# A change to a kernel

A Trainium2 kernel in raw Bass. Each change is traced through the code before it is run; then its result is given, and at the end why.

## The inputs

From the reference program:

~~~python
kernel_name = 'mk_dlrm_tower_d1_rec_r8_f29b60'
~~~

The reference program's inputs, by name, type and shape:

~~~text
r_dense_features: float32 [2048, 128]
ids: int32 [2048, 26]
tbl_0: float32 [1000, 128]
tbl_1: float32 [125000, 128]
tbl_2: float32 [12500, 128]
tbl_3: float32 [1250, 128]
tbl_4: float32 [12500, 128]
tbl_5: float32 [1000, 128]
tbl_6: float32 [1250, 128]
tbl_7: float32 [1000, 128]
tbl_8: float32 [1000, 128]
tbl_9: float32 [1000, 128]
tbl_10: float32 [12500, 128]
tbl_11: float32 [1000, 128]
tbl_12: float32 [1250, 128]
tbl_13: float32 [1250, 128]
tbl_14: float32 [1250, 128]
tbl_15: float32 [1000, 128]
tbl_16: float32 [1000, 128]
tbl_17: float32 [12500, 128]
tbl_18: float32 [1250, 128]
tbl_19: float32 [1250, 128]
tbl_20: float32 [1000, 128]
tbl_21: float32 [1000, 128]
tbl_22: float32 [1250, 128]
tbl_23: float32 [1000, 128]
tbl_24: float32 [1250, 128]
tbl_25: float32 [12500, 128]
W_top1: float32 [607, 512]
b_top1: float32 [512]
W_top2: float32 [512, 256]
b_top2: float32 [256]
W_top3: float32 [256, 1]
~~~

## The kernel

This version passes the check below.

~~~python
from contextlib import ExitStack
import numpy as np
import concourse.bass as bass
from concourse import mybir
F32 = mybir.dt.float32
F32R = mybir.dt.float32r
F16 = mybir.dt.float16
I32 = mybir.dt.int32
ALU = mybir.AluOpType
ACT = mybir.ActivationFunctionType
P = 128
TABLES = 26
N = TABLES + 1
B = 2048
HOT_ROWS = 1000
HOT = 8
ROWS = [1000, 125000, 12500, 1250, 12500, 1000, 1250, 1000, 1000, 1000, 12500, 1000, 1250, 1250, 1250, 1000, 1000,
        12500, 1250, 1250, 1000, 1000, 1250, 1000, 1250, 12500]
HOT_TABLES = [f for f in range(TABLES) if ROWS[f] == HOT_ROWS][:HOT]
GATHERED_TABLES = [f for f in range(TABLES) if f not in HOT_TABLES]
GATHERED = len(GATHERED_TABLES)
FEATURES = [0] + [1 + f for f in GATHERED_TABLES + HOT_TABLES]
HOT_FEATURE = 1 + GATHERED
HOT_P = 125
HOT_STEPS = HOT_ROWS // HOT_P
HALF_STEPS = HOT_STEPS // 2
LOOKUPS = 2 * HOT
TILE_COUNT = B // P
GROUP = 256
GROUPS = B // GROUP
TILES = GROUP // P
SLOTS = 2 * TILES
HALF = N // 2
UNITS = HALF + 1
CHUNKS = 3
UNIT_P = UNITS * N // CHUNKS
H1, H2 = 512, 256
H1_CHUNKS, H2_CHUNKS = H1 // P, H2 // P
BLOCK = 4
BLOCK_COLS = BLOCK * N
TILE_BLOCKS = P // BLOCK
GROUP_BLOCKS = GROUP // BLOCK
BANK_BLOCKS = 512 // BLOCK_COLS
ROUND_BLOCKS = BANK_BLOCKS
TILE_ROUNDS = TILE_BLOCKS // ROUND_BLOCKS
ROUNDS = TILES * TILE_ROUNDS
PER_BANK = 4
TILE_BANKS = -(-HOT_FEATURE // PER_BANK)
TRANSPOSE_USES = TILES * TILE_BANKS
MLP_USES = H1_CHUNKS + H2_CHUNKS + 1
STEPS = [
    "B0 G0 Q0 G1 H0 G2 Q1 H1 G3 Q2 H2 G4 H3 Q3 G5 H4 S0 W0 Q4 G6 H5 M0 W1 G7 M1 H6 W2 M2 M3 H7".split(),
    "G0 M4 G1 M5 Q0 G2 H8 M6 G3 H9 Q1 G4 H10 W5 Q2 H11 G5 H12 Q3 G6 H13 W3 Q4 H14 H15 G7 W4".split(),
]
LAST_STEPS = [
    "G0 Q0 G1 Q1 G2 Q2 G3 Q3 G4 Q4 G5 G6 G7".split(),
    "G0 G1 S0 G2 G3 G4 G5 G6 G7 M0 M1 M2 M3 M4 M5 M6".split(),
]
FIRST_STEPS = "H0 H1 H2 Q0 H3 H4 H5 Q1 H6 H7 H8 Q2 H9 H10 H11 Q3 H12 H13 Q4 H14 H15".split()
WIDE = 32
def dlrm_tower(nc, dense, ids, hot_ids, row_numbers, tables, w1_dense, w1_again, w1_units, b1, w2, b2, w3, identity, late_rows, bounce, y):
    ctx = ExitStack()
    with ctx:
        def sb(name, shape, dtype):
            return ctx.enter_context(nc.sbuf_tensor(name, shape, dtype))
        def ps(name, shape):
            return ctx.enter_context(nc.psum_tensor(name, shape, F32))
        def sem(name):
            return ctx.enter_context(nc.semaphore(name))
        identity_sb = sb("identity_sb", [P, P], F32)
        late_sb = sb("late_sb", [P, HALF], I32)
        w1d_sb = sb("w1d_sb", [P, H1], F32)
        w1u_hi = sb("w1u_hi", [UNIT_P, CHUNKS, H1], F32R)
        w1u_lo = sb("w1u_lo", [UNIT_P, CHUNKS, H1], F32R)
        w2_hi = sb("w2_hi", [P, H1_CHUNKS, H2], F32R)
        w2_lo = sb("w2_lo", [P, H1_CHUNKS, H2], F32R)
        w3_sb = sb("w3_sb", [P, H2_CHUNKS], F32)
        b1_sb = sb("b1_sb", [P, H1_CHUNKS], F32)
        b2_sb = sb("b2_sb", [P, H2_CHUNKS], F32)
        ids_sb = sb("ids_sb", [P, SLOTS, TABLES], I32)
        rows = sb("rows", [P, TILES, HOT_FEATURE, P], F32)
        hot_ids_sb = sb("hot_ids_sb", [P, B], F16)
        selector = sb("selector", [P, HOT], F16)
        row_numbers_sb = sb("row_numbers_sb", [HOT_P, HOT_STEPS], F32)
        table_hi = sb("table_hi", [HOT_P, HOT, HOT_STEPS, P], F32R)
        table_lo = sb("table_lo", [HOT_P, HOT, HOT_STEPS, P], F32R)
        one_hot = sb("one_hot", [HOT_P, 2, HALF_STEPS, GROUP], F32R)
        embed_t = sb("embed_t", [P, SLOTS, P, WIDE], F32)
        units = sb("units", [P, 2, UNITS, GROUP_BLOCKS], F32)
        packed_hi = sb("packed_hi", [UNIT_P, CHUNKS, GROUP], F32R)
        packed_lo = sb("packed_lo", [UNIT_P, CHUNKS, GROUP], F32R)
        hidden1_hi = sb("hidden1_hi", [P, H1_CHUNKS, GROUP], F32R)
        hidden1_lo = sb("hidden1_lo", [P, H1_CHUNKS, GROUP], F32R)
        scratch = sb("scratch", [P, 4, GROUP], F32)
        y_sb = sb("y_sb", [P, TILE_COUNT], F32)
        packed_raw = scratch[0:UNIT_P, 0:CHUNKS, :]
        hidden1_raw = scratch[:, 0:2, :]
        last_packed_raw = rows[0:UNIT_P, 0, 0:2 * CHUNKS, :].rearrange("p (c x) d -> p c (x d)", c=CHUNKS)
        hidden2 = scratch[:, 2:4, :]
        y_rows = scratch[0:TILE_COUNT, 0, 0:P]
        raw_tables = []
        for k in range(HOT):
            place = embed_t[0:HOT_P, TILES:SLOTS].rearrange("p t b f -> p (t b f)")
            at = place[:, k * HOT_STEPS * P:(k + 1) * HOT_STEPS * P]
            raw_tables.append(at.rearrange("p (j d) -> p j d", d=P))
        landing = [scratch[:, 0:2, :].rearrange("p c b -> p (c b)"), scratch[:, 2:4, :].rearrange("p c b -> p (c b)"),
                   units[:, 1].rearrange("p k q -> p (k q)")[:, 0:H1]]
        w1a_sb = landing[2]
        transpose_ps = ps("transpose_ps", [P, 2, PER_BANK, P])
        gram_ps = ps("gram_ps", [P, 2, 512])
        hot_ids_ps = ps("hot_ids_ps", [P, 512])
        hot_ps = ps("hot_ps", [P, 512])
        mlp_ps = ps("mlp_ps", [P, 2, 512])
        weights_loaded = sem("weights_loaded")
        pieces_loaded = sem("pieces_loaded")
        const_loaded = sem("const_loaded")
        late_loaded = sem("late_loaded")
        ids_loaded = [sem(f"ids_loaded{i}") for i in range(SLOTS)]
        gathered = [[sem(f"gathered{i}_{u}") for u in range(TILE_BANKS)] for i in range(TILES)]
        dense_loaded = [sem(f"dense_loaded{i}") for i in range(TILES)]
        raw_loaded = [sem(f"raw_loaded{k}") for k in range(HOT)]
        hi_split = sem("hi_split")
        lo_split = sem("lo_split")
        hot_ids_zeroed = sem("hot_ids_zeroed")
        hot_ids_loaded = sem("hot_ids_loaded")
        selector_ready = sem("selector_ready")
        hot_ids_ready = sem("hot_ids_ready")
        one_hot_ready = sem("one_hot_ready")
        hot_ready = sem("hot_ready")
        hot_copied = sem("hot_copied")
        padding_zeroed = sem("padding_zeroed")
        weights_hi = sem("weights_hi")
        weights_lo = sem("weights_lo")
        w1_summed = sem("w1_summed")
        gathers_begun = sem("gathers_begun")
        rounds_begun = sem("rounds_begun")
        transposed = sem("transposed")
        embed_copied = sem("embed_copied")
        gram_ready = sem("gram_ready")
        late_copied = sem("late_copied")
        early_copied = sem("early_copied")
        units_stored = sem("units_stored")
        units_packed = sem("units_packed")
        units_hi = sem("units_hi")
        units_lo = sem("units_lo")
        hidden1_split = sem("hidden1_split")
        mlp_ready = sem("mlp_ready")
        mlp_copied = sem("mlp_copied")
        y_stored = sem("y_stored")
        pieces = [(landing[c][0:UNIT_P], w1u_hi[:, c, :], w1u_lo[:, c, :]) for c in range(CHUNKS)]
        pieces.append((scratch[:, :, :], w2_hi[:, :, :], w2_lo[:, :, :]))
        def features(u):
            return range(PER_BANK * u, min(HOT_FEATURE, PER_BANK * (u + 1)))
        def gathers(u):
            return [f for f in features(u) if f > 0]
        def gram_slot(i):
            return gram_ps[:, i % 2, 0:BANK_BLOCKS * BLOCK_COLS].rearrange("p (q s m) -> p q s m", s=BLOCK, m=N)
        def unit_slot(buf, s, r, first, last):
            at = units[32 * s:32 * s + 32, buf, first:last, r * ROUND_BLOCKS:(r + 1) * ROUND_BLOCKS]
            return at.rearrange("p k q -> p q k")
        block = ctx.enter_context(nc.Block())
        @block.sync
        def _(sp):
            def load_ids(t, slot):
                sp.dma_start(ids_sb[:, slot, :], ids[bass.ds(t * P, P), :]).then_inc(ids_loaded[slot], 16)
            def load_dense(t, t2):
                sp.dma_start(rows[:, t2, 0, :], dense[bass.ds(t * P, P), :]).then_inc(dense_loaded[t2], 16)
            def load_hot_table(k):
                sp.dma_start(raw_tables[k], tables[HOT_TABLES[k]].rearrange("(p j) d -> p j d", p=HOT_P)).then_inc(
                    raw_loaded[k], 16)
            def pack(g, buf, landing):
                sp.wait_ge(early_copied, ROUNDS * (g + 1))
                for s in range(BLOCK):
                    sp.dma_start(bounce.rearrange("(n k) (s q) -> s n k q", n=N, s=BLOCK)[s],
                                 units[32 * s:32 * s + N, buf, :, :]).then_inc(units_stored, 16)
                sp.wait_ge(units_stored, 16 * BLOCK * (g + 1))
                sp.dma_start(landing, bounce.rearrange("(p c) b -> p c b", c=CHUNKS)).then_inc(units_packed, 16)
            def group(g, buf, loads=(True, True), last_weights=False, landing=packed_raw):
                for t2 in range(TILES):
                    if loads[0]:
                        sp.wait_ge(transposed, TRANSPOSE_USES * g + TILE_BANKS * (t2 + 1))
                        load_dense(TILES * (g + 1) + t2, t2)
                    if loads[1]:
                        load_ids(TILES * (g + 2) + t2, buf * TILES + t2)
                if last_weights:
                    sp.wait_ge(weights_lo, CHUNKS)
                    sp.dma_start(scratch[:, :, :], w2.rearrange("(c p) h -> p c h", p=P)).then_inc(weights_loaded, 16)
                    sp.dma_start(w1a_sb, w1_again).then_inc(weights_loaded, 16)
                pack(g, buf, landing)
            load_ids(0, 0)
            sp.dma_start(identity_sb[:, :], identity).then_inc(const_loaded, 16)
            sp.dma_start(row_numbers_sb[:, :], row_numbers).then_inc(const_loaded, 16)
            load_hot_table(0)
            load_hot_table(1)
            for slot in range(1, SLOTS):
                load_ids(slot, slot)
            for t2 in range(TILES):
                load_dense(t2, t2)
            sp.dma_start(late_sb[:, :], late_rows).then_inc(late_loaded, 16)
            for k in range(2, HOT):
                load_hot_table(k)
            for c in range(CHUNKS):
                sp.dma_start(pieces[c][0], w1_units.rearrange("(p c) h -> c p h", c=CHUNKS)[c]).then_inc(pieces_loaded, 16)
            sp.dma_start(w1d_sb[:, :], w1_dense).then_inc(weights_loaded, 16)
            sp.dma_start(b1_sb[:, :], b1).then_inc(weights_loaded, 16)
            sp.dma_start(b2_sb[:, :], b2).then_inc(weights_loaded, 16)
            sp.dma_start(w3_sb[:, :], w3).then_inc(weights_loaded, 16)
            group(0, 0, last_weights=True)
            group(1, 1)
            with sp.Fori(1, GROUPS // 2 - 1) as i:
                group(2 * i, 0)
                group(2 * i + 1, 1)
            group(GROUPS - 2, 0, loads=(True, False))
            sp.wait_ge(units_packed, 16 * (GROUPS - 1))
            group(GROUPS - 1, 1, loads=(False, False), landing=last_packed_raw)
            sp.wait_ge(mlp_copied, MLP_USES * GROUPS + 2)
            sp.dma_start(y.rearrange("(t p) c -> t (p c)", p=P), y_rows).then_inc(y_stored, 16)
            sp.wait_ge(y_stored, 16)
        @block.gpsimd
        def _(pool):
            def gather(i, slot, first):
                t2 = slot % TILES
                pool.wait_ge(ids_loaded[slot], 16 * (i + 1))
                if not first:
                    pool.sem_inc(gathers_begun, 1)
                for u in range(TILE_BANKS):
                    if not first:
                        pool.wait_ge(transposed, TILE_BANKS * (SLOTS * i + slot - TILES) + u + 1)
                        pool.sem_inc(gathers_begun, 1)
                    for f in gathers(u):
                        table = GATHERED_TABLES[f - 1]
                        nc.gpsimd.indirect_dma_start(
                            rows[:, t2, f, :], None, tables[table],
                            bass.IndirectOffsetOnAxis(ids_sb[:, slot, table:table + 1], 0)).then_inc(gathered[t2][u], 16)
            pool.wait_ge(hot_ids_zeroed, 1)
            nc.gpsimd.dma_start(hot_ids_sb[0:HOT, :], hot_ids).then_inc(hot_ids_loaded, 16)
            for slot in range(SLOTS):
                gather(0, slot, slot < TILES)
            with pool.Fori(1, TILE_COUNT // SLOTS) as i:
                for slot in range(SLOTS):
                    gather(i, slot, False)
        def next_tile(g, buf, t2):
            return (g, buf, 1) if t2 == 0 else (g + 1, 1 - buf, 0)
        @block.scalar
        def _(act):
            def embed_copy(g, buf, t2, u):
                use = t2 * TILE_BANKS + u
                act.wait_ge(transposed, TRANSPOSE_USES * g + use + 1)
                f = features(u)
                out = embed_t[:, buf * TILES + t2, :, f[0]:f[-1] + 1].rearrange("p b n -> p n b")
                nc.scalar.copy(out, transpose_ps[:, use % 2, 0:len(f), :]).then_inc(embed_copied, 1)
            def mlp_copy(g, buf, m):
                act.wait_ge(mlp_ready, MLP_USES * g + m + 1)
                src = mlp_ps[:, m % 2, 0:GROUP]
                if m < H1_CHUNKS:
                    if m >= 2:
                        act.wait_ge(hidden1_split, H1_CHUNKS * g + m - 1)
                    nc.scalar.activation(hidden1_raw[:, m % 2, :], src, ACT.Relu, bias=b1_sb[:, m:m + 1])
                    nc.scalar.activation(hidden1_hi[:, m, :], src, ACT.Relu, bias=b1_sb[:, m:m + 1]).then_inc(mlp_copied, 1)
                elif m < H1_CHUNKS + H2_CHUNKS:
                    c = m - H1_CHUNKS
                    nc.scalar.activation(hidden2[:, c, :].rearrange("p (q s) -> p s q", s=BLOCK),
                                         src.rearrange("p (s q) -> p s q", s=BLOCK),
                                         ACT.Relu, bias=b2_sb[:, c:c + 1]).then_inc(mlp_copied, 1)
                else:
                    nc.scalar.copy(y_sb[:, bass.ds(g * TILES, TILES)], src[:, 0:TILES]).then_inc(mlp_copied, 1)
            def units_upper(g, landing=packed_raw):
                act.wait_ge(units_packed, 16 * (g + 1))
                nc.scalar.copy(packed_hi[:, :, :], landing).then_inc(units_hi, 1)
            def late_columns(g, buf, r):
                act.wait_ge(gram_ready, ROUNDS * g + r + 1)
                for s in range(BLOCK):
                    last = nc.scalar.copy(unit_slot(buf, s, r, 0, UNITS), gram_slot(r)[32 * s:32 * s + 32, :, s, HALF:N])
                last.then_inc(late_copied, 1)
            def hot_copy(g, k, buf):
                act.wait_ge(hot_ready, LOOKUPS * g + 2 * (k + 1))
                out = embed_t[:, buf * TILES:(buf + 1) * TILES, :, HOT_FEATURE + k]
                nc.scalar.copy(out, hot_ps[:, 0:GROUP].rearrange("p (t b) -> p t b", t=TILES)).then_inc(hot_copied, 1)
            def group(g, buf, steps, mlp_before=True):
                for t2 in range(TILES):
                    for step, n in [(x[0], int(x[1:])) for x in steps[t2]]:
                        if step == "G":
                            late_columns(g, buf, t2 * TILE_ROUNDS + n)
                        elif step == "Q":
                            embed_copy(*next_tile(g, buf, t2), n)
                        elif step == "H" and n % 2 == 1:
                            hot_copy(g + 1, n // 2, 1 - buf)
                        elif step == "S" and mlp_before:
                            units_upper(g - 1)
                        elif step == "M" and mlp_before:
                            mlp_copy(g - 1, 1 - buf, n)
                        elif step == "W" and not mlp_before and n < len(pieces):
                            weights_upper(n)
            act.sem_inc(mlp_copied, 1)
            def split_hi(k):
                act.wait_ge(raw_loaded[k], 16)
                nc.scalar.copy(table_hi[:, k], raw_tables[k]).then_inc(hi_split, 1)
            def weights_upper(n):
                if n < CHUNKS:
                    act.wait_ge(pieces_loaded, 16 * CHUNKS)
                else:
                    act.wait_ge(weights_loaded, 16 * 6)
                loaded, hi, _ = pieces[n]
                nc.scalar.copy(hi, loaded).then_inc(weights_hi, 1)
            split_hi(0)
            for step, n in [(x[0], int(x[1:])) for x in FIRST_STEPS]:
                if step == "H" and n % 2 == 0 and n // 2 + 1 < HOT:
                    split_hi(n // 2 + 1)
                elif step == "H" and n % 2 == 1:
                    hot_copy(0, n // 2, 0)
                elif step == "Q":
                    embed_copy(0, 0, 0, n)
            group(0, 0, STEPS, False)
            with act.Fori(0, GROUPS // 2 - 1) as i:
                group(2 * i + 1, 1, STEPS)
                group(2 * i + 2, 0, STEPS)
            group(GROUPS - 1, 1, LAST_STEPS)
            units_upper(GROUPS - 1, last_packed_raw)
            for m in range(MLP_USES):
                mlp_copy(GROUPS - 1, 1, m)
            act.wait_ge(mlp_ready, MLP_USES * GROUPS + 1)
            nc.scalar.copy(y_rows, mlp_ps[0:TILE_COUNT, 1, 0:P]).then_inc(mlp_copied, 1)
        @block.vector
        def _(dve):
            def early_columns(g, buf, r):
                dve.wait_ge(late_copied, ROUNDS * g + r + 1)
                dve.sem_inc(rounds_begun, 1)
                for s in range(BLOCK):
                    rows_taken = late_sb[32 * s:32 * s + 32, None, :].to_broadcast([32, BANK_BLOCKS, HALF])
                    last = nc.vector.copy_predicated(unit_slot(buf, s, r, 1, UNITS), rows_taken,
                                                     gram_slot(r)[32 * s:32 * s + 32, :, s, 0:HALF])
                last.then_inc(early_copied, 1)
            def zero_padding(first_slot):
                nc.vector.memset(embed_t[:, first_slot:first_slot + 2, :, N:WIDE], 0.0).then_inc(padding_zeroed, 1)
            def make_one_hot(g, n, first=False):
                k, half = n // 2, n % 2
                if not first:
                    dve.wait_ge(hot_ready, LOOKUPS * g + n - 1)
                if half == 0:
                    dve.wait_ge(hot_ids_ready, HOT * g + k + 1)
                steps = slice(half * HALF_STEPS, (half + 1) * HALF_STEPS)
                ids_over = hot_ids_ps[0:HOT_P, None, 0:GROUP].to_broadcast([HOT_P, HALF_STEPS, GROUP])
                numbers_over = row_numbers_sb[:, steps, None].to_broadcast([HOT_P, HALF_STEPS, GROUP])
                nc.vector.tensor_tensor(one_hot[:, half], ids_over, numbers_over, ALU.is_equal).then_inc(one_hot_ready, 1)
            def lower(whole, hi, lo):
                return nc.vector.tensor_tensor(lo, whole, hi.bitcast(F32), ALU.subtract)
            def split_lo(k):
                dve.wait_ge(hi_split, k + 1)
                lower(raw_tables[k], table_hi[:, k], table_lo[:, k]).then_inc(lo_split, 1)
            def units_lower(g, landing=packed_raw):
                dve.wait_ge(units_hi, g + 1)
                lower(landing, packed_hi[:, :, :], packed_lo[:, :, :]).then_inc(units_lo, 1)
            def hidden1_lower(g, m):
                dve.wait_ge(mlp_copied, MLP_USES * g + m + 2)
                lower(hidden1_raw[:, m % 2, :], hidden1_hi[:, m, :], hidden1_lo[:, m, :]).then_inc(hidden1_split, 1)
            def group(g, buf, steps, mlp_before=True):
                for t2 in range(TILES):
                    for step, n in [(x[0], int(x[1:])) for x in steps[t2]]:
                        if step == "G":
                            early_columns(g, buf, t2 * TILE_ROUNDS + n)
                        elif step == "B":
                            make_one_hot(g + 1, 0)
                            make_one_hot(g + 1, 1)
                        elif step == "H" and n + 2 < LOOKUPS:
                            make_one_hot(g + 1, n + 2)
                        elif step == "S" and mlp_before:
                            units_lower(g - 1)
                        elif step == "M" and mlp_before and n < H1_CHUNKS:
                            hidden1_lower(g - 1, n)
                        elif step == "W" and not mlp_before and n < len(pieces):
                            dve.wait_ge(weights_hi, n + 1)
                            lower(*pieces[n]).then_inc(weights_lo, 1)
                        elif step == "W" and not mlp_before and n == len(pieces):
                            dve.wait_ge(weights_loaded, 16 * 6)
                            nc.vector.tensor_tensor(w1d_sb[:, :], w1d_sb[:, :], w1a_sb, ALU.add).then_inc(w1_summed, 1)
                        elif step == "W" and not mlp_before:
                            dve.wait_ge(lo_split, HOT)
                            zero_padding(TILES)
            nc.vector.memset(hot_ids_sb[:, :], 0.0).then_inc(hot_ids_zeroed, 1)
            zero_padding(0)
            dve.wait_ge(const_loaded, 16 * 2)
            nc.vector.tensor_copy(selector[:, :], identity_sb[:, 0:HOT]).then_inc(selector_ready, 1)
            make_one_hot(0, 0, first=True)
            split_lo(0)
            make_one_hot(0, 1, first=True)
            for step, n in [(x[0], int(x[1:])) for x in FIRST_STEPS]:
                if step == "H" and n % 2 == 0 and n // 2 + 1 < HOT:
                    split_lo(n // 2 + 1)
                if step == "H" and n + 2 < LOOKUPS:
                    make_one_hot(0, n + 2)
            dve.wait_ge(late_loaded, 16)
            group(0, 0, STEPS, False)
            with dve.Fori(0, GROUPS // 2 - 1) as i:
                group(2 * i + 1, 1, STEPS)
                group(2 * i + 2, 0, STEPS)
            group(GROUPS - 1, 1, LAST_STEPS)
            units_lower(GROUPS - 1, last_packed_raw)
            for m in range(H1_CHUNKS):
                hidden1_lower(GROUPS - 1, m)
        @block.tensor
        def _(pe):
            def transposes(g, buf, t2, u, first=False):
                use = t2 * TILE_BANKS + u
                if u == 0:
                    pe.wait_ge(dense_loaded[t2], 16 * (g + 1))
                pe.wait_ge(gathered[t2][u], 16 * len(gathers(u)) * (g + 1))
                if not (first and use < 2):
                    pe.wait_ge(embed_copied, TRANSPOSE_USES * g + use - 1)
                for i, f in enumerate(features(u)):
                    last = nc.tensor.transpose(transpose_ps[:, use % 2, i, :], rows[:, t2, f, :], identity_sb[:, :])
                last.then_inc(transposed, 1)
            def broadcast_ids(g, k):
                nc.tensor.matmul(hot_ids_ps[0:HOT_P, 0:GROUP], selector[:, k:k + 1].to_broadcast([P, HOT_P]),
                                 hot_ids_sb[:, bass.ds(g * GROUP, GROUP)],
                                 start=True, stop=True).then_inc(hot_ids_ready, 1)
            def look_up(g, n, first=False):
                k, half = n // 2, n % 2
                pe.wait_ge(one_hot_ready, LOOKUPS * g + n + 1)
                if half == 0 and first:
                    pe.wait_ge(lo_split, k + 1)
                if half == 0 and not (first and k == 0):
                    pe.wait_ge(hot_copied, HOT * g + k)
                for j in range(HALF_STEPS):
                    step = half * HALF_STEPS + j
                    for table in (table_hi, table_lo):
                        last = nc.tensor.matmul(hot_ps[:, 0:GROUP], table[:, k, step, :], one_hot[:, half, j, :],
                                                start=(step == 0 and table is table_hi),
                                                stop=(step == HOT_STEPS - 1 and table is table_lo))
                last.then_inc(hot_ready, 1)
                if half == 0 and k + 1 < HOT:
                    pe.wait_ge(one_hot_ready, LOOKUPS * g + n + 2)
                    broadcast_ids(g, k + 1)
            def gram(g, buf, t2, n, first):
                r = t2 * TILE_ROUNDS + n
                if n == 0:
                    done = (t2 + 1) * TILE_BANKS
                    pe.wait_ge(embed_copied, TRANSPOSE_USES * g + done)
                    pe.wait_ge(hot_copied, HOT * (g + 1))
                if not (first and r < 2):
                    pe.wait_ge(early_copied, ROUNDS * g + r - 1)
                slot = buf * TILES + t2
                for i in range(ROUND_BLOCKS):
                    b = n * ROUND_BLOCKS + i
                    last = nc.tensor.matmul(gram_ps[:, r % 2, i * BLOCK_COLS:(i + 1) * BLOCK_COLS],
                                            embed_t[:, slot, b * BLOCK:(b + 1) * BLOCK, :],
                                            embed_t[:, slot, b * BLOCK:(b + 1) * BLOCK, 0:N],
                                            start=True, stop=True)
                last.then_inc(gram_ready, 1)
            def dense_columns(buf):
                whole = embed_t[:, buf * TILES:(buf + 1) * TILES, :, 0]
                return whole.rearrange("p t (q s) -> p s t q", s=BLOCK)
            def three_products(out, w, x, start, stop):
                nc.tensor.matmul(out, w[0], x[0], start=start, stop=False)
                nc.tensor.matmul(out, w[0], x[1], start=False, stop=False)
                return nc.tensor.matmul(out, w[1], x[0], start=False, stop=stop)
            def mlp(g, buf, m):
                out = mlp_ps[:, m % 2, 0:GROUP]
                need = H1_CHUNKS + H2_CHUNKS if m == H1_CHUNKS + H2_CHUNKS else max(m - 1, 0)
                pe.wait_ge(mlp_copied, MLP_USES * g + need + 1)
                if m < H1_CHUNKS:
                    h = slice(m * P, (m + 1) * P)
                    nc.tensor.matmul(out, w1d_sb[:, h], dense_columns(buf), start=True, stop=False)
                    if m == 0:
                        pe.wait_ge(units_lo, g + 1)
                    for c in range(CHUNKS):
                        last = three_products(out, (w1u_hi[:, c, h], w1u_lo[:, c, h]),
                                              (packed_hi[:, c, :], packed_lo[:, c, :]), False, c == CHUNKS - 1)
                elif m < H1_CHUNKS + H2_CHUNKS:
                    if m == H1_CHUNKS:
                        pe.wait_ge(hidden1_split, H1_CHUNKS * (g + 1))
                    h = slice((m - H1_CHUNKS) * P, (m - H1_CHUNKS + 1) * P)
                    for c in range(H1_CHUNKS):
                        last = three_products(out, (w2_hi[:, c, h], w2_lo[:, c, h]),
                                              (hidden1_hi[:, c, :], hidden1_lo[:, c, :]), c == 0, c == H1_CHUNKS - 1)
                else:
                    for t in range(TILES):
                        for c in range(H2_CHUNKS):
                            last = nc.tensor.matmul(out[:, t:t + 1], hidden2[:, c, t * P:(t + 1) * P], w3_sb[:, c:c + 1],
                                                    start=(c == 0), stop=(c == H2_CHUNKS - 1))
                last.then_inc(mlp_ready, 1)
            def group(g, buf, steps, first=False):
                for t2 in range(TILES):
                    for step, n in [(x[0], int(x[1:])) for x in steps[t2]]:
                        if step == "G":
                            gram(g, buf, t2, n, first)
                        elif step == "Q":
                            transposes(*next_tile(g, buf, t2), n)
                        elif step == "B":
                            broadcast_ids(g + 1, 0)
                        elif step == "H":
                            look_up(g + 1, n)
                        elif step == "M" and not first:
                            mlp(g - 1, 1 - buf, n)
            pe.wait_ge(const_loaded, 16 * 2)
            pe.wait_ge(selector_ready, 1)
            pe.wait_ge(hot_ids_loaded, 16)
            broadcast_ids(0, 0)
            for step, n in [(x[0], int(x[1:])) for x in FIRST_STEPS]:
                if step == "H":
                    look_up(0, n, first=True)
                else:
                    transposes(0, 0, 0, n, first=True)
            pe.wait_ge(padding_zeroed, 1)
            group(0, 0, STEPS, first=True)
            pe.wait_ge(w1_summed, 1)
            pe.wait_ge(weights_loaded, 16 * 6)
            pe.wait_ge(padding_zeroed, 2)
            pe.wait_ge(weights_lo, len(pieces))
            with pe.Fori(0, GROUPS // 2 - 1) as i:
                group(2 * i + 1, 1, STEPS)
                group(2 * i + 2, 0, STEPS)
            group(GROUPS - 1, 1, LAST_STEPS)
            for m in range(MLP_USES):
                mlp(GROUPS - 1, 1, m)
            pe.wait_ge(mlp_copied, MLP_USES * GROUPS + 1)
            nc.tensor.transpose(mlp_ps[0:TILE_COUNT, 1, 0:P], y_sb[:, :], identity_sb[:, :]).then_inc(mlp_ready, 1)
def unit_rows():
    def pair(i, j):
        i, j = min(i, j), max(i, j)
        return P + i * N - i * (i + 1) // 2 + (j - i - 1)
    seen, rows = set(), -np.ones((N, UNITS), int)
    for k in range(UNITS):
        for n in range(N):
            m = k - 1 if k and k <= n < k + HALF else HALF + k
            row = pair(FEATURES[n], FEATURES[m]) if n != m else -1
            if row not in seen | {-1}:
                seen.add(row)
                rows[n, k] = row
    assert len(seen) == N * (N - 1) // 2
    return rows.reshape(-1)
def by_partition(x):
    return np.ascontiguousarray(x.reshape(-1, P).T)
def kernel(**inputs):
    import concourse.bacc as bacc
    from concourse.bass_utils import run_bass_kernel_spmd
    a = {name: np.asarray(x) for name, x in inputs.items()}
    pairs = P + N * (N - 1) // 2
    w1 = a["W_top1"]
    where = unit_rows()
    w1_units = np.zeros((UNITS * N, H1), w1.dtype)
    w1_units[where >= 0] = w1[where[where >= 0]]
    late = np.zeros((BLOCK, 32, HALF), np.int32)
    for k in range(1, UNITS):
        late[:, k:k + HALF, k - 1] = 1
    given = {
        "dense": a["r_dense_features"], "ids": a["ids"], "hot_ids": np.ascontiguousarray(a["ids"].T[HOT_TABLES]),
        "row_numbers": np.arange(HOT_ROWS, dtype=np.float32).reshape(HOT_P, HOT_STEPS),
        **{f"table{f}": a[f"tbl_{f}"] for f in range(TABLES)},
        "w1_dense": np.ascontiguousarray(w1[0:P]), "w1_again": np.ascontiguousarray(w1[pairs:]), "w1_units": w1_units,
        "b1": by_partition(a["b_top1"]), "w2": a["W_top2"], "b2": by_partition(a["b_top2"]), "w3": by_partition(a["W_top3"]),
        "identity": np.eye(P, dtype=np.float32), "late_rows": late.reshape(P, HALF),
    }
    nc = bacc.Bacc("TRN2", target_bir_lowering=False, num_devices=1)
    aps = {n: nc.dram_tensor(n, x.shape, mybir.dt.from_np(x.dtype), kind="ExternalInput").ap() for n, x in given.items()}
    y = nc.dram_tensor("y", (B, 1), F32, kind="ExternalOutput").ap()
    bounce = nc.dram_tensor("bounce", (UNITS * N, GROUP), F32, kind="Internal").ap()
    tables = [aps.pop(f"table{f}") for f in range(TABLES)]
    dlrm_tower(nc, tables=tables, bounce=bounce, y=y, **aps)
    result = run_bass_kernel_spmd(nc, [given], core_ids=[0])
    return result.results[0]["y"]
~~~

## The check

Each version is built for the chip and then run in the instruction-level simulator with its race detector on. The run must end, and the outputs must be finite and agree with the reference within bounds. A version can fail by a data race, a semaphore race, a deadlock, NaN or inf, wrong values, a read of memory that it has not written, or a refusal by the build. The simulator fills memory that was never written with NaN and refuses most reads of bytes that still belong to an earlier tile.

## Change 1, to the kernel above

~~~diff
--- before.py
+++ after.py
@@ -30,6 +30,7 @@
 GROUPS = B // GROUP
 TILES = GROUP // P
 SLOTS = 2 * TILES
+RAW_PLACES = TILES * N // HOT_STEPS
 HALF = N // 2
 UNITS = HALF + 1
 CHUNKS = 3
@@ -37,11 +38,9 @@
 H1, H2 = 512, 256
 H1_CHUNKS, H2_CHUNKS = H1 // P, H2 // P
 BLOCK = 4
-BLOCK_COLS = BLOCK * N
 TILE_BLOCKS = P // BLOCK
 GROUP_BLOCKS = GROUP // BLOCK
-BANK_BLOCKS = 512 // BLOCK_COLS
-ROUND_BLOCKS = BANK_BLOCKS
+ROUND_BLOCKS = 16
 TILE_ROUNDS = TILE_BLOCKS // ROUND_BLOCKS
 ROUNDS = TILES * TILE_ROUNDS
 PER_BANK = 4
@@ -49,15 +48,14 @@
 TRANSPOSE_USES = TILES * TILE_BANKS
 MLP_USES = H1_CHUNKS + H2_CHUNKS + 1
 STEPS = [
-    "B0 G0 Q0 G1 H0 G2 Q1 H1 G3 Q2 H2 G4 H3 Q3 G5 H4 S0 W0 Q4 G6 H5 M0 W1 G7 M1 H6 W2 M2 M3 H7".split(),
-    "G0 M4 G1 M5 Q0 G2 H8 M6 G3 H9 Q1 G4 H10 W5 Q2 H11 G5 H12 Q3 G6 H13 W3 Q4 H14 H15 G7 W4".split(),
+    "B0 G0 S0 H0 G1 Q0 H1 M0 H2 M1 Q1 H3 M2 W0 H4 M3 Q2 H5 W1 Q3 H6 W2 Q4 H7".split(),
+    "G0 M4 H8 M5 H9 Q0 M6 H10 G1 H11 Q1 H12 Q2 W3 H13 H14 Q3 W4 H15 Q4".split(),
 ]
 LAST_STEPS = [
-    "G0 Q0 G1 Q1 G2 Q2 G3 Q3 G4 Q4 G5 G6 G7".split(),
-    "G0 G1 S0 G2 G3 G4 G5 G6 G7 M0 M1 M2 M3 M4 M5 M6".split(),
+    "G0 Q0 G1 S0 Q1 M0 M1 Q2 M2 M3 Q3 M4 M5 M6 Q4".split(),
+    "G0 G1".split(),
 ]
 FIRST_STEPS = "H0 H1 H2 Q0 H3 H4 H5 Q1 H6 H7 H8 Q2 H9 H10 H11 Q3 H12 H13 Q4 H14 H15".split()
-WIDE = 32
 def dlrm_tower(nc, dense, ids, hot_ids, row_numbers, tables, w1_dense, w1_again, w1_units, b1, w2, b2, w3, identity, late_rows, bounce, y):
     ctx = ExitStack()
     with ctx:
@@ -85,7 +83,7 @@
         table_hi = sb("table_hi", [HOT_P, HOT, HOT_STEPS, P], F32R)
         table_lo = sb("table_lo", [HOT_P, HOT, HOT_STEPS, P], F32R)
         one_hot = sb("one_hot", [HOT_P, 2, HALF_STEPS, GROUP], F32R)
-        embed_t = sb("embed_t", [P, SLOTS, P, WIDE], F32)
+        embed_t = sb("embed_t", [P, SLOTS, P, N], F32)
         units = sb("units", [P, 2, UNITS, GROUP_BLOCKS], F32)
         packed_hi = sb("packed_hi", [UNIT_P, CHUNKS, GROUP], F32R)
         packed_lo = sb("packed_lo", [UNIT_P, CHUNKS, GROUP], F32R)
@@ -98,11 +96,11 @@
         last_packed_raw = rows[0:UNIT_P, 0, 0:2 * CHUNKS, :].rearrange("p (c x) d -> p c (x d)", c=CHUNKS)
         hidden2 = scratch[:, 2:4, :]
         y_rows = scratch[0:TILE_COUNT, 0, 0:P]
+        place = embed_t[0:HOT_P, TILES:SLOTS].rearrange("p t b f -> p (t b f)")
         raw_tables = []
         for k in range(HOT):
-            place = embed_t[0:HOT_P, TILES:SLOTS].rearrange("p t b f -> p (t b f)")
-            at = place[:, k * HOT_STEPS * P:(k + 1) * HOT_STEPS * P]
-            raw_tables.append(at.rearrange("p (j d) -> p j d", d=P))
+            at = k % RAW_PLACES * HOT_STEPS * P
+            raw_tables.append(place[:, at:at + HOT_STEPS * P].rearrange("p (j d) -> p j d", d=P))
         landing = [scratch[:, 0:2, :].rearrange("p c b -> p (c b)"), scratch[:, 2:4, :].rearrange("p c b -> p (c b)"),
                    units[:, 1].rearrange("p k q -> p (k q)")[:, 0:H1]]
         w1a_sb = landing[2]
@@ -153,11 +151,10 @@
             return range(PER_BANK * u, min(HOT_FEATURE, PER_BANK * (u + 1)))
         def gathers(u):
             return [f for f in features(u) if f > 0]
-        def gram_slot(i):
-            return gram_ps[:, i % 2, 0:BANK_BLOCKS * BLOCK_COLS].rearrange("p (q s m) -> p q s m", s=BLOCK, m=N)
-        def unit_slot(buf, s, r, first, last):
-            at = units[32 * s:32 * s + 32, buf, first:last, r * ROUND_BLOCKS:(r + 1) * ROUND_BLOCKS]
-            return at.rearrange("p k q -> p q k")
+        def gram_slot(i, first, last):
+            return gram_ps[:, i % 2, 0:ROUND_BLOCKS * N].rearrange("p (q m) -> p q m", m=N)[:, :, first:last]
+        def unit_slot(buf, r, first, last):
+            return units[:, buf, first:last, r * ROUND_BLOCKS:(r + 1) * ROUND_BLOCKS].rearrange("p k q -> p q k")
         block = ctx.enter_context(nc.Block())
         @block.sync
         def _(sp):
@@ -166,6 +163,8 @@
             def load_dense(t, t2):
                 sp.dma_start(rows[:, t2, 0, :], dense[bass.ds(t * P, P), :]).then_inc(dense_loaded[t2], 16)
             def load_hot_table(k):
+                if k >= RAW_PLACES:
+                    sp.wait_ge(lo_split, k - RAW_PLACES + 1)
                 sp.dma_start(raw_tables[k], tables[HOT_TABLES[k]].rearrange("(p j) d -> p j d", p=HOT_P)).then_inc(
                     raw_loaded[k], 16)
             def pack(g, buf, landing):
@@ -186,6 +185,7 @@
                     sp.wait_ge(weights_lo, CHUNKS)
                     sp.dma_start(scratch[:, :, :], w2.rearrange("(c p) h -> p c h", p=P)).then_inc(weights_loaded, 16)
                     sp.dma_start(w1a_sb, w1_again).then_inc(weights_loaded, 16)
+                    sp.wait_ge(weights_lo, len(pieces))
                 pack(g, buf, landing)
             load_ids(0, 0)
             sp.dma_start(identity_sb[:, :], identity).then_inc(const_loaded, 16)
@@ -197,7 +197,7 @@
             for t2 in range(TILES):
                 load_dense(t2, t2)
             sp.dma_start(late_sb[:, :], late_rows).then_inc(late_loaded, 16)
-            for k in range(2, HOT):
+            for k in range(2, min(HOT, RAW_PLACES)):
                 load_hot_table(k)
             for c in range(CHUNKS):
                 sp.dma_start(pieces[c][0], w1_units.rearrange("(p c) h -> c p h", c=CHUNKS)[c]).then_inc(pieces_loaded, 16)
@@ -205,6 +205,8 @@
             sp.dma_start(b1_sb[:, :], b1).then_inc(weights_loaded, 16)
             sp.dma_start(b2_sb[:, :], b2).then_inc(weights_loaded, 16)
             sp.dma_start(w3_sb[:, :], w3).then_inc(weights_loaded, 16)
+            for k in range(RAW_PLACES, HOT):
+                load_hot_table(k)
             group(0, 0, last_weights=True)
             group(1, 1)
             with sp.Fori(1, GROUPS // 2 - 1) as i:
@@ -269,9 +271,7 @@
                 nc.scalar.copy(packed_hi[:, :, :], landing).then_inc(units_hi, 1)
             def late_columns(g, buf, r):
                 act.wait_ge(gram_ready, ROUNDS * g + r + 1)
-                for s in range(BLOCK):
-                    last = nc.scalar.copy(unit_slot(buf, s, r, 0, UNITS), gram_slot(r)[32 * s:32 * s + 32, :, s, HALF:N])
-                last.then_inc(late_copied, 1)
+                nc.scalar.copy(unit_slot(buf, r, 0, UNITS), gram_slot(r, HALF, N)).then_inc(late_copied, 1)
             def hot_copy(g, k, buf):
                 act.wait_ge(hot_ready, LOOKUPS * g + 2 * (k + 1))
                 out = embed_t[:, buf * TILES:(buf + 1) * TILES, :, HOT_FEATURE + k]
@@ -325,13 +325,9 @@
             def early_columns(g, buf, r):
                 dve.wait_ge(late_copied, ROUNDS * g + r + 1)
                 dve.sem_inc(rounds_begun, 1)
-                for s in range(BLOCK):
-                    rows_taken = late_sb[32 * s:32 * s + 32, None, :].to_broadcast([32, BANK_BLOCKS, HALF])
-                    last = nc.vector.copy_predicated(unit_slot(buf, s, r, 1, UNITS), rows_taken,
-                                                     gram_slot(r)[32 * s:32 * s + 32, :, s, 0:HALF])
-                last.then_inc(early_copied, 1)
-            def zero_padding(first_slot):
-                nc.vector.memset(embed_t[:, first_slot:first_slot + 2, :, N:WIDE], 0.0).then_inc(padding_zeroed, 1)
+                rows_taken = late_sb[:, None, :].to_broadcast([P, ROUND_BLOCKS, HALF])
+                nc.vector.copy_predicated(unit_slot(buf, r, 1, UNITS), rows_taken, gram_slot(r, 0, HALF)).then_inc(
+                    early_copied, 1)
             def make_one_hot(g, n, first=False):
                 k, half = n // 2, n % 2
                 if not first:
@@ -373,11 +369,8 @@
                         elif step == "W" and not mlp_before and n == len(pieces):
                             dve.wait_ge(weights_loaded, 16 * 6)
                             nc.vector.tensor_tensor(w1d_sb[:, :], w1d_sb[:, :], w1a_sb, ALU.add).then_inc(w1_summed, 1)
-                        elif step == "W" and not mlp_before:
-                            dve.wait_ge(lo_split, HOT)
-                            zero_padding(TILES)
             nc.vector.memset(hot_ids_sb[:, :], 0.0).then_inc(hot_ids_zeroed, 1)
-            zero_padding(0)
+            nc.vector.memset(gram_ps[:, :, :], 0.0).then_inc(padding_zeroed, 1)
             dve.wait_ge(const_loaded, 16 * 2)
             nc.vector.tensor_copy(selector[:, :], identity_sb[:, 0:HOT]).then_inc(selector_ready, 1)
             make_one_hot(0, 0, first=True)
@@ -439,12 +432,11 @@
                 if not (first and r < 2):
                     pe.wait_ge(early_copied, ROUNDS * g + r - 1)
                 slot = buf * TILES + t2
-                for i in range(ROUND_BLOCKS):
-                    b = n * ROUND_BLOCKS + i
-                    last = nc.tensor.matmul(gram_ps[:, r % 2, i * BLOCK_COLS:(i + 1) * BLOCK_COLS],
-                                            embed_t[:, slot, b * BLOCK:(b + 1) * BLOCK, :],
-                                            embed_t[:, slot, b * BLOCK:(b + 1) * BLOCK, 0:N],
-                                            start=True, stop=True)
+                for q in range(ROUND_BLOCKS):
+                    for s in range(BLOCK):
+                        b = (n * ROUND_BLOCKS + q) * BLOCK + s
+                        last = nc.tensor.matmul(gram_ps[32 * s:32 * s + N, r % 2, q * N:(q + 1) * N],
+                                                embed_t[:, slot, b, :], embed_t[:, slot, b, :], start=True, stop=True)
                 last.then_inc(gram_ready, 1)
             def dense_columns(buf):
                 whole = embed_t[:, buf * TILES:(buf + 1) * TILES, :, 0]
@@ -504,7 +496,6 @@
             group(0, 0, STEPS, first=True)
             pe.wait_ge(w1_summed, 1)
             pe.wait_ge(weights_loaded, 16 * 6)
-            pe.wait_ge(padding_zeroed, 2)
             pe.wait_ge(weights_lo, len(pieces))
             with pe.Fori(0, GROUPS // 2 - 1) as i:
                 group(2 * i + 1, 1, STEPS)
~~~

### Trace

1. The diff, hunk by hunk.
- Constants: `RAW_PLACES = TILES * N // HOT_STEPS` = 54 // 8 = 6. `BLOCK_COLS` and `BANK_BLOCKS` go; `ROUND_BLOCKS` is 16, so `TILE_ROUNDS` = 2 and `ROUNDS` = 4 (was 16).
- `STEPS` and `LAST_STEPS`: two G steps per tile, S and M moved, W5 gone; `WIDE` removed.
- `embed_t`: last dim 32 becomes 27.
- `raw_tables`: six places, tables 6 and 7 reuse places 0 and 1.
- `gram_slot`, `unit_slot`: whole 128 partitions, 16 blocks.
- SP: `lo_split` wait before tables 6 and 7, which load later; new `weights_lo` wait before `pack`.
- ACT and DVE: one copy and one predicated copy per round; padding memsets replaced by a memset of `gram_ps`.
- PE: `gram` runs 64 matmuls of 27x27 per round; the `padding_zeroed` 2 wait is removed.

2. Names and shapes. The remaining uses of the removed names sat in the `embed_t` allocation, `gram`, `gram_slot`, `early_columns` and `zero_padding`, all rewritten or removed. A round takes 16 * 27 = 432 fp32, below the 512 of a bank. `r` runs 0 to 3, and `r * 16 + 16` reaches 64 = `GROUP_BLOCKS`. `embed_t` shrinks, so space is not at risk.

3. `gram` operands. Stationary and moving are `embed_t[:, slot, b, :]`, each [128, 27]; the output is `gram_ps[32 * s:32 * s + N, ...]`, 27 partitions at 0, 32, 64 or 96. The Trainium skill's TensorE page permits output starts at 0/32/64/96 as column tiles. The last one covers 96 to 122. K = 128, so there are no different row tiles; its PSUM page says different column tiles may access one bank at the same time. Whether the builder derives the tile position from the output is not printed, which leaves a small risk of refusal.

4. Do the many `start=True` matmuls in a bank destroy one another? Each is a whole group (`start=True, stop=True`) and overwrites its own columns. Clearing the written-bits leaves earlier data in place, and no later matmul accumulates there. Closed.

5. Who writes partitions 27 to 31 of each quadrant, which the 128-partition copies now read? `nc.vector.memset(gram_ps[:, :, :], 0.0)` writes both banks in fp32, a legal PSUM dtype for VectorE. `pe.wait_ge(padding_zeroed, 1)` precedes `group(0, 0, ...)`, and ACT reads only after `gram_ready`. These rows stay zero and `pack` takes only `32 * s:32 * s + N`. Closed.

6. Values. Tile sample `(n * 16 + q) * 4 + s` lands at partitions 32s, columns 27q, and is copied to unit column `r * 16 + q`. With r = 3 (t2 = 1, n = 1), q = 15 the column is 63 and the sample is 127 of tile 1. That matches `(s q)` in `bounce` and `p s t q` in `dense_columns`. ACT copies 14 columns, 13 to 26, into k 0 to 13; DVE covers columns 0 to 12 in k 1 to 13. The mask is [128, 16, 13], and only one DVE tensor input is in PSUM.

7. Bank reuse. Group 0, r = 2 waits `early_copied` 1; group 1, r = 0 waits 3, meaning group 0's r = 2 has left bank 0; group 7, r = 3 waits 30, its bank's previous round being the 30th. DVE waits `late_copied` 4g + r + 1, so ACT and DVE never hold one bank together. Each round gives one increment on each semaphore.

8. Raw tables. The place holds 2 * 128 * 27 = 6912 floats, and six tables take 6144. Table 6 waits `lo_split` 1, table 7 waits 2. `split_lo(0)` itself waits `hi_split` 1, so both readers are finished before the reload. Is there a cycle? SP has already issued tables 0 to 5, dense, pieces and the small weights. `split_lo(0)` and `split_lo(1)` need only those and the first id broadcast, while ACT first needs table 6 at H10. No cycle.

9. Does group 1 data enter `embed_t[:, 2:4]` before the raw tables are read? In first-phase H14, PE waits `lo_split` 8. `hot_copy(1, ...)` waits `hot_ready` from later lookups, and `embed_copy(1, 1, 0, ...)` waits later transposes. Those writes are therefore ordered after every split. The removed `padding_zeroed` 2 wait guarded only columns 27 to 31, which no longer exist.

10. Weight staging. With short groups, could `pack(0)` overwrite `scratch` while it holds `w2`? Tile 1 has G1 before W3, so `early_copied` 4 alone would not protect it. The new `sp.wait_ge(weights_lo, len(pieces))` does: the fourth increment follows ACT's and DVE's reads. W3 needs `weights_loaded` 96, six DMAs all issued before that wait, so SP cannot block it. `units[:, 1]` holds `w1_again` until W4; PE waits `w1_summed` before group 1, so ACT's first write there follows.

11. Does the moved MLP still leave `scratch` before `pack(g)`? Group 3: PE runs M6 for group 2 before G1 of tile 1 (r = 3). The Trainium skill states that matmuls complete in program order. `early_copied` 16 therefore follows M6's reads of `hidden2`; the DVE and ACT M steps also precede that G1. The same chain frees `packed_hi` and `packed_lo`, read in M0 to M3, before the next S0. `hidden1_raw` is written only after `mlp_ready`, which follows `units_lo`.

12. `bounce` and `units` reuse. ACT's S0 in group g waits `units_packed` 16g, before its r = 3 copy; that passes through `late_copied` and `early_copied` to SP before it overwrites `bounce`. `units[buf]` of group g - 2 was packed before S0 of group g - 1 passed. Before the last pack SP additionally waits 16 * 7, and its landing is `rows` tile 0, whose group 7 transposes ran in group 6.

13. Step order by hand. B0 makes one-hots 0 and 1; H0 on PE needs exactly those. H0 on DVE makes 2 after `hot_ready` advances, H1 makes 3, and H15 makes none. ACT copies at odd H, which the next even lookup awaits. All 16 H are present across the two tiles. S0 waits only for `pack(g - 1)`, which depends on group g - 1. M0 follows S0 on every engine; M2 on ACT waits for the split of M0. Q0 to Q4 are complete in both STEPS tiles; `LAST_STEPS` has Q0 to Q4 for tile 1 and then G0 G1.

14. `dense_columns` reads the old half in M0 to M3 of tile 0; overwriting column 0 there starts with tile 1's Q0, after those matmuls on PE. Hot copies during tile 0 touch only columns 19 and above. In `LAST_STEPS` Q writes slot 3 while the MLP reads slots 0 and 1. Closed.

15. Forecast: the traced orders, counts and values hold. The riskiest new access is `pack(0)` landing on staged `w2`, closed by `sp.wait_ge(weights_lo, len(pieces))`. What remains is a builder objection to the column-tiled output at partition 96, against which the Trainium skill speaks. A pass is expected.

Verdict before the run: it passes the check (chance of passing: 85 in 100).

### Result

The version passed the check.

## Why change 1 passed

A near version failed with a data race:

~~~text
RaceCondition: Single-core race (core 0)
WRITE(scratch) without proper synchronization with prior op READ(scratch) which is DVE instruction #50, but this WRITE is only synchronized with DVE instructions through #47. The current op is SDMA packets on HWDGE queue of SP (qSPDynamicHW) engines 0,1,2,3,4,5,6,7,8,9,10,11,12,13 (#34 on engine 0).
Prior Instruction I-1403 : DVE TensorTensor wait:S[weights_hi]>=4 out=[dt.float32r@w2_lo_set:[[1024, 128], [1, 1024]]] in=[dt.float32@scratch_set:[[1024, 128], [1, 1024]], dt.float32@w2_hi_set:[[1024, 128], [1, 1024]]] op=AluOpType.subtract  update:S[weights_lo]++1
[cut]
~~~

From that version to this one:

~~~diff
--- before.py
+++ after.py
@@ -186,4 +186,5 @@
                     sp.dma_start(scratch[:, :, :], w2.rearrange("(c p) h -> p c h", p=P)).then_inc(weights_loaded, 16)
                     sp.dma_start(w1a_sb, w1_again).then_inc(weights_loaded, 16)
+                    sp.wait_ge(weights_lo, len(pieces))
                 pack(g, buf, landing)
             load_ids(0, 0)
~~~

The easiest place to break was the first `pack(0)`. It lands on `packed_raw`, part of `scratch`, where `w2` is staged for the split at W3. `sp.wait_ge(early_copied, ROUNDS * (g + 1))` releases that landing at `early_copied` 4, the increment of G1 in tile 1. The new steps read `G1 H11 Q1 H12 Q2 W3`, so W3 comes after that increment.

The near version lacks `sp.wait_ge(weights_lo, len(pieces))`. Its message says the SP write is ordered only through DVE #47 and names the reader, #50 (I-1403), a subtract into `w2_lo` that increments `weights_lo`. The code fits: G1, the one-hots at H11 and H12, then W3, make #47 to #50.

In this version SP waits for `weights_lo` 4, an increment carried by that very subtract, and its `weights_hi` 4 wait puts ACT's read of `scratch` first too. There is no cycle: W3 needs `weights_loaded` 96, and all six DMAs are issued before the wait.

The kernel before the change had no such wait; there W3 preceded G7, so `early_copied` 16 already covered it. The rule, from the code and the message: a count orders only work up to the instruction that increments it. The chip was not run.

The trace in hindsight. The forecast was right. Step 10 decided it: it saw that G1 precedes W3, that `early_copied` 4 "alone would not protect it", and that the `weights_lo` wait does; the near run's race is that pair. Recounted: 432 fp32 per round, 6912 floats of place against 6144 used, waits of 3 and 30 in step 7, table 6 first needed at H10, all agree. Step 3 left open how the builder places an output at partition 96; the pass settles that the build and simulator accept it, and nothing about the chip.

To carry over. When steps are reordered so that a shared buffer's last staged reader falls after the increment that releases its next DMA write, check that the writer waits on that reader's own semaphore, or on a later increment that covers the read, and that everything the reader needs from the writer's engine is issued before the wait.
